# Low-rank product moved to its own PSUM banks, with the residual added on VectorE and the whole five-engine schedule re-staggered

A Trainium2 kernel in raw Bass, reviewed for correctness before it was run.

## The reference

~~~python
import numpy as np
import jax
import jax.numpy as jnp
def _softmax(x, axis=-1):
    return jax.nn.softmax(x, axis=axis)
def _gelu(x):
    return jax.nn.gelu(x, approximate=True)
def _silu(x):
    return jax.nn.silu(x)
def _sigmoid(x):
    return jax.nn.sigmoid(x)
def _layernorm(x, axis=-1, eps=1e-05):
    m = jnp.mean(x, axis=axis, keepdims=True)
    v = jnp.var(x, axis=axis, keepdims=True)
    return (x - m) / jnp.sqrt(v + eps)
def _scatter_add(tgt, idx, src, axis=0):
    return tgt.at[idx].add(src)
def _segment_sum(src, seg, n):
    return jax.ops.segment_sum(src, seg, n)
kernel_name = 'mk_cond_resid_d2_seqx_r2_7e80f1'
def setup_inputs(seed: int=0):
    np.random.seed(seed)
    _w = jnp.asarray
    def _rec_inputs():
        import jax
        import jax.numpy as jnp
        _rk = jax.random.key(seed)
        x = -7.109e-05 + 0.9999 * jax.random.normal(jax.random.fold_in(_rk, 1), (64, 128, 2048), jnp.float32)
        _lenS = 128 - jax.random.randint(jax.random.fold_in(_rk, 7), (64,), 0, max(1, 128 // 4) + 1, jnp.int32)
        _lenS2 = 128 - jax.random.randint(jax.random.fold_in(_rk, 8), (64,), 0, max(1, 128 // 4) + 1, jnp.int32)
        itok_B_0_15 = jax.random.randint(jax.random.fold_in(_rk, 11), (64,), 0, 16, jnp.int32)
        itok_B_4_50 = jax.random.randint(jax.random.fold_in(_rk, 12), (64,), 4, 51, jnp.int32)
        return (x, itok_B_0_15, itok_B_4_50)
    x, itok_B_0_15, itok_B_4_50 = _rec_inputs()
    def _L0_cond_setup():
        import jax, jax.numpy as jnp
        import numpy as np
        NUM_CONDITIONS = 16
        IN_CH = 128
        OUT_CH = 128
        B = 64
        T = 2048
        key = jax.random.key(seed)
        k_x, k_w, k_c = jax.random.split(key, 3)
        x = jax.random.normal(k_x, (B, IN_CH, T), dtype=jnp.float32)
        bound = float(np.sqrt(6.0 / IN_CH))
        weights = jax.random.uniform(k_w, (NUM_CONDITIONS, IN_CH, OUT_CH), dtype=jnp.float32, minval=-bound, maxval=bound)
        condition = jax.random.randint(k_c, (B,), 0, NUM_CONDITIONS, dtype=jnp.int64)
        return {'x': x, 'weights': weights, 'condition': condition}
    _L0_cond_all = _L0_cond_setup()
    _L0_cond_in = {k: v for k, v in _L0_cond_all.items() if k in ('weights',)}
    del _L0_cond_all
    def _L1_cond_setup():
        import jax, jax.numpy as jnp
        import numpy as np
        RANK = 16
        ALPHA = 16.0
        SCALING = ALPHA / RANK
        key = jax.random.key(seed)
        k1, k2, k3, k4 = jax.random.split(key, 4)
        batch, n_tok, d_in, d_out, n_adapters, rank = (8, 1024, 2048, 2048, 64, RANK)
        x = jax.random.normal(k1, (batch, n_tok, d_in), dtype=jnp.float32)
        A = jax.random.normal(k2, (n_adapters, d_out, rank), dtype=jnp.float32) * 0.02
        B = jax.random.normal(k3, (n_adapters, rank, d_in), dtype=jnp.float32)
        adapter_ids = jax.random.randint(k4, (batch,), 0, n_adapters, dtype=jnp.int32)
        return {'x': x, 'A': A, 'B': B, 'adapter_ids': adapter_ids}
    _L1_cond_all = _L1_cond_setup()
    _L1_cond_in = {k: v for k, v in _L1_cond_all.items() if k in ('A', 'B')}
    del _L1_cond_all
    return {'x': x, 'itok_B_0_15': itok_B_0_15, 'itok_B_4_50': itok_B_4_50, 'L0_cond_weights': _L0_cond_in['weights'], 'L1_cond_A': _L1_cond_in['A'], 'L1_cond_B': _L1_cond_in['B']}
def reference(x, itok_B_0_15, itok_B_4_50, L0_cond_weights, L1_cond_A, L1_cond_B):
    import jax
    import jax.numpy as jnp
    def _L0_cond_ref(x, weights, condition):
        import jax, jax.numpy as jnp
        import numpy as np
        NUM_CONDITIONS = 16
        IN_CH = 128
        OUT_CH = 128
        B = 64
        T = 2048
        W = weights[condition]
        return jnp.einsum('bct,bcd->bdt', x, W)
    def _L1_cond_ref(x, A, B, adapter_ids):
        import jax, jax.numpy as jnp
        import numpy as np
        RANK = 16
        ALPHA = 16.0
        SCALING = ALPHA / RANK
        B_req = B[adapter_ids]
        A_req = A[adapter_ids]
        Bx = jnp.einsum('bni,bri->bnr', x, B_req)
        out = jnp.einsum('bnr,bor->bno', Bx, A_req)
        return out * SCALING
    x = x + _L0_cond_ref(x, L0_cond_weights, itok_B_0_15)
    x = x + _L1_cond_ref(x, L1_cond_A, L1_cond_B, itok_B_4_50)
    return x
_drawn_inputs = setup_inputs
def setup_inputs(seed=0):
    import zlib
    import numpy as np
    out = dict(_drawn_inputs(seed))
    spreads = {}
    factors = {}
    for name, (base, spread) in spreads.items():
        noise = np.random.default_rng([zlib.crc32(name.encode()), seed]).standard_normal(out[name].shape)
        drawn = base * np.exp(spread * noise) if base else spread * noise
        out[name] = jnp.asarray(drawn.astype(out[name].dtype))
    for name, factor in factors.items():
        out[name] = (out[name] * factor).astype(out[name].dtype)
    return out
~~~

## The kernel before

This version passed the check below.

~~~python
from contextlib import ExitStack
import concourse.bass as bass
from concourse import mybir
F32 = mybir.dt.float32
F32R = mybir.dt.float32r
I32 = mybir.dt.int32
ALU = mybir.AluOpType
AX = mybir.AxisListType
P = 128
BATCHES, CHANNELS, TIME = 64, 128, 2048
CONDITIONS = 16
RANK = 16
HL = 2 * RANK
TILE = 32
CHUNKS = TIME // P
UNITS = 4
IN_UNIT = CHUNKS // UNITS
UNIT = IN_UNIT * P
BLOCK = 32
QUADS = P // BLOCK
JS = UNIT // BLOCK
LEAVES = (3, 0, 1, 2)
BY_ACT, BY_DVE = LEAVES[0::2], LEAVES[1::2]
BODY = 4
TURNS = BATCHES // BODY
def live(count):
    return not (isinstance(count, int) and count <= 0)
def exists(b, last):
    return not (last and b >= BODY)
def cond_lora_residual(nc, x, cond_ids, adapter_ids, weights, lora, out):
    with ExitStack() as ctx:
        def sbuf(name, shape, dtype=F32):
            return ctx.enter_context(nc.sbuf_tensor(name, shape, dtype))
        def psum(name):
            return ctx.enter_context(nc.psum_tensor(name, [P, UNIT], F32))
        def sem(name):
            return ctx.enter_context(nc.semaphore(name))
        ident = sbuf("ident", [P, P])
        spread = sbuf("spread", [P, P // RANK, RANK])
        w_all = sbuf("w_all", [P, CONDITIONS, P])
        ids = sbuf("ids", [1, 2, BATCHES], I32)
        w_first = [sbuf(f"w_first{k}", [P, P]) for k in range(2)]
        x_in = [sbuf(f"x_in{k}", [P, TIME]) for k in range(BODY)]
        x_out = [sbuf(f"x_out{k}", [P, TIME]) for k in range(BODY)]
        m_sel = [sbuf(f"m_sel{k}", [P, P]) for k in range(BODY)]
        ab_in = [sbuf(f"ab_in{k}", [P, (CHUNKS + JS) * RANK]) for k in range(BODY)]
        a_hl = [sbuf(f"a_hl{i}", [P, JS, HL], F32R) for i in range(2)]
        at_turn = sbuf("at_turn", [P, JS, BLOCK])
        at = [sbuf(f"at{i}", [P, JS, BLOCK], F32R) for i in range(2)]
        ft = [[sbuf(f"ft{i}{u}", [P, UNIT]) for u in range(UNITS)] for i in range(2)]
        z_t = sbuf("z_t", [P, P])
        g_hi = sbuf("g_hi", [P, P], F32R)
        g_lo = sbuf("g_lo", [P, P], F32R)
        f_last = psum("f_last")
        f_bank = [[psum(f"f_bank{i}{u}") for u in range(UNITS - 1)] + [f_last] for i in range(2)]
        zg_bank = psum("zg_bank")
        z_ps = zg_bank[:, 0:P]
        g_ps = zg_bank[:, P:2 * P]
        ids_in = sem("ids_in")
        w_in = sem("w_in")
        w_first_in = [sem(f"w_first_in{k}") for k in range(2)]
        first_loaded = [sem(f"first_loaded{u}") for u in range(UNITS)]
        x_loaded = [sem(f"x_loaded{k}") for k in range(BODY)]
        ab_loaded = [sem(f"ab_loaded{k}") for k in range(BODY)]
        stored = [sem(f"stored{k}") for k in range(BODY)]
        ident_zeroed = sem("ident_zeroed")
        ident_made = sem("ident_made")
        constants_made = sem("constants_made")
        m_picked = sem("m_picked")
        a_rounded = sem("a_rounded")
        a_split = sem("a_split")
        a_turned = sem("a_turned")
        at_made = sem("at_made")
        f_made = sem("f_made")
        copied = sem("copied")
        z_done = sem("z_done")
        z_joined = sem("z_joined")
        g_done = sem("g_done")
        g_rounded = sem("g_rounded")
        g_split = sem("g_split")
        low_done = sem("low_done")
        act_evacuated = sem("act_evacuated")
        dve_evacuated = sem("dve_evacuated")
        def raw_a(k):
            return ab_in[k][:, CHUNKS * RANK:].rearrange("p (j r) -> p j r", r=RANK)
        block = ctx.enter_context(nc.Block())
        @block.sync
        def _(sp):
            def adapter_of(b):
                return sp.value_load(ids[0:1, 1, bass.ds(b, 1)], min_val=0, max_val=lora.shape[0] - 1)
            def load_x(k, b):
                sp.dma_start(x_in[k][:], x[b]).then_inc(x_loaded[k], 16)
            def load_ab(k, adapter):
                sp.dma_start(ab_in[k][:], lora[adapter]).then_inc(ab_loaded[k], 16)
            sp.dma_start(ids[0:1, 0, :], cond_ids).then_inc(ids_in, 16)
            sp.dma_start(ids[0:1, 1, :], adapter_ids).then_inc(ids_in, 16)
            for u in range(UNITS):
                cols = slice(UNIT * u, UNIT * (u + 1))
                sp.dma_start(x_in[0][:, cols], x[0, :, cols]).then_inc(first_loaded[u], 16)
            sp.wait_ge(ids_in, 32)
            for k in range(2):
                cond = sp.value_load(ids[0:1, 0, k:k + 1], min_val=0, max_val=CONDITIONS - 1)
                sp.dma_start(w_first[k][:], weights[cond]).then_inc(w_first_in[k], 16)
                load_ab(k, adapter_of(k))
                if k == 0:
                    load_x(1, 1)
            sp.dma_start(w_all[:], weights.rearrange("m c d -> c m d")).then_inc(w_in, 16)
            for k in range(2, BODY):
                load_x(k, k)
                load_ab(k, adapter_of(k))
            def turn(q, last):
                for k in range(BODY):
                    b = BODY * q + k
                    if not last:
                        sp.wait_ge(f_made, UNITS * (b + 1))
                        load_x(k, b + BODY)
                        adapter = adapter_of(b + BODY)
                        sp.wait_ge(z_done, b + 1)
                        sp.wait_ge(a_split, b + 1)
                        load_ab(k, adapter)
                    if not (last and k >= BODY - 2):
                        sp.wait_ge(act_evacuated, len(BY_ACT) * (b + 1))
                        sp.wait_ge(dve_evacuated, len(BY_DVE) * (b + 1))
                        sp.dma_start(out[b], x_out[k][:]).then_inc(stored[k], 16)
            turn(0, False)
            with sp.Fori(1, TURNS - 1) as q:
                turn(q, False)
            turn(TURNS - 1, True)
            for b in (BATCHES - 2, BATCHES - 1):
                for i, u in enumerate(LEAVES):
                    cols = slice(UNIT * u, UNIT * (u + 1))
                    if u in BY_ACT:
                        sp.wait_ge(act_evacuated, len(BY_ACT) * b + i // 2 + 1)
                    else:
                        sp.wait_ge(dve_evacuated, len(BY_DVE) * b + i // 2 + 1)
                    sp.dma_start(out[b, :, cols], x_out[b % BODY][:, cols]).then_inc(stored[b % BODY], 16)
            for k in range(BODY):
                sp.wait_ge(stored[k], 16 * (TURNS if k < BODY - 2 else TURNS - 1 + UNITS))
        @block.gpsimd
        def _(pool):
            nc.gpsimd.memset(ident[:], 0.0).then_inc(ident_zeroed, 1)
            pool.wait_ge(ident_zeroed, 1)
            nc.gpsimd.affine_select(out=ident[:], in_=ident[:], compare_op=ALU.not_equal, fill=1.0, base=0,
                                    pattern=[[-1, P]], channel_multiplier=1).then_inc(ident_made, 1)
            def pick_m(k, b):
                cond = pool.value_load(ids[0:1, 0, bass.ds(b, 1)], min_val=0, max_val=CONDITIONS - 1)
                nc.gpsimd.tensor_tensor(m_sel[k][:], w_all[:, cond, :], ident[:], ALU.add).then_inc(m_picked, 1)
            def round_a(k):
                nc.gpsimd.tensor_copy(a_hl[k % 2][:, :, 0:RANK], raw_a(k)).then_inc(a_rounded, 1)
            def rest_of_a(k, b):
                pool.wait_ge(a_rounded, b + 1)
                nc.gpsimd.tensor_tensor(a_hl[k % 2][:, :, RANK:HL], raw_a(k), a_hl[k % 2][:, :, 0:RANK],
                                        ALU.subtract).then_inc(a_split, 1)
            def place_at(k):
                nc.gpsimd.tensor_copy(at[k % 2][:], at_turn[:]).then_inc(at_made, 1)
            pool.wait_ge(ids_in, 32)
            pool.wait_ge(ident_made, 1)
            for k in range(2):
                pool.wait_ge(w_first_in[k], 16)
                nc.gpsimd.tensor_tensor(m_sel[k][:], w_first[k][:], ident[:], ALU.add).then_inc(m_picked, 1)
            for k in range(2):
                pool.wait_ge(ab_loaded[k], 16)
                round_a(k)
                rest_of_a(k, k)
            pool.wait_ge(a_turned, 1)
            place_at(0)
            pool.wait_ge(w_in, 16)
            pick_m(2, 2)
            def turn(q, last):
                for k in range(BODY):
                    b = BODY * q + k
                    if exists(k + 3, last):
                        if live(UNITS * b):
                            pool.wait_ge(f_made, UNITS * b)
                        if exists(k + 2, last):
                            pool.wait_ge(a_turned, b + 1)
                            pool.wait_ge(ab_loaded[(k + 2) % BODY], 16 * (q + (k + 2) // BODY + 1))
                        pick_m((k + 3) % BODY, b + 3)
                    if exists(k + 2, last):
                        if not exists(k + 3, last):
                            pool.wait_ge(a_turned, b + 1)
                            pool.wait_ge(ab_loaded[(k + 2) % BODY], 16 * TURNS)
                        round_a((k + 2) % BODY)
                        pool.wait_ge(a_turned, b + 2)
                        if live(b):
                            pool.wait_ge(low_done, b)
                        rest_of_a((k + 2) % BODY, b + 2)
                        place_at(k + 1)
                if last:
                    pool.wait_ge(a_turned, BATCHES)
                    pool.wait_ge(low_done, BATCHES - 2)
                    place_at(BODY - 1)
            turn(0, False)
            with pool.Fori(1, TURNS - 1) as q:
                turn(q, False)
            turn(TURNS - 1, True)
        @block.scalar
        def _(act):
            def copy_unit(k, u, b):
                act.wait_ge(f_made, UNITS * b + u + 1)
                nc.scalar.copy(ft[k % 2][u][:], f_bank[k % 2][u][:]).then_inc(copied, 1)
            def evacuate(k, u):
                nc.scalar.copy(x_out[k][:, UNIT * u:UNIT * (u + 1)], f_bank[k % 2][u][:]).then_inc(act_evacuated, 1)
            for u in range(UNITS):
                copy_unit(0, u, 0)
            for u in range(UNITS - 1):
                copy_unit(1, u, 1)
            def turn(q, last):
                for k in range(BODY):
                    b = BODY * q + k
                    if live(q):
                        act.wait_ge(stored[k], 16 * q)
                    act.wait_ge(low_done, b + 1)
                    for u in BY_ACT:
                        evacuate(k, u)
                    if exists(k + 1, last):
                        copy_unit(k + 1, UNITS - 1, b + 1)
                    if exists(k + 2, last):
                        for u in range(UNITS - 1):
                            copy_unit(k + 2, u, b + 2)
            turn(0, False)
            with act.Fori(1, TURNS - 1) as q:
                turn(q, False)
            turn(TURNS - 1, True)
        @block.vector
        def _(dve):
            def evacuate(k, u):
                nc.vector.tensor_copy(x_out[k][:, UNIT * u:UNIT * (u + 1)], f_bank[k % 2][u][:]).then_inc(dve_evacuated, 1)
            def turn_a(k, b):
                dve.wait_ge(a_split, b + 1)
                if live(b):
                    dve.wait_ge(at_made, b)
                nc.vector.transpose(at_turn[:], a_hl[k % 2][:].bitcast(F32)).then_inc(a_turned, 1)
            def join_z(b):
                dve.wait_ge(z_done, b + 1)
                nc.vector.tensor_copy(z_t[:], z_ps).then_inc(z_joined, 1)
            def split_g(b):
                dve.wait_ge(g_done, b + 1)
                nc.vector.tensor_copy(g_hi[:], g_ps).then_inc(g_rounded, 1)
                dve.wait_ge(g_rounded, b + 1)
                nc.vector.tensor_tensor(g_lo[:], g_ps, g_hi[:], ALU.subtract).then_inc(g_split, 1)
            nc.vector.memset(z_ps, 0.0).then_inc(constants_made, 1)
            dve.wait_ge(ident_made, 1)
            first_halves = ident[:].rearrange("k (m t r) -> k t r m", t=TILE // RANK, r=RANK)[:, 0:1]
            nc.vector.tensor_reduce(spread[:], first_halves.to_broadcast([P, P // RANK, RANK, P // TILE]),
                                    AX.X, ALU.add).then_inc(constants_made, 1)
            turn_a(0, 0)
            join_z(0)
            split_g(0)
            def turn(q, last):
                for k in range(BODY):
                    b = BODY * q + k
                    if live(q):
                        dve.wait_ge(stored[k], 16 * q)
                    dve.wait_ge(low_done, b + 1)
                    for u in BY_DVE:
                        evacuate(k, u)
                    if exists(k + 1, last):
                        turn_a(k + 1, b + 1)
                        join_z(b + 1)
                        split_g(b + 1)
            turn(0, False)
            with dve.Fori(1, TURNS - 1) as q:
                turn(q, False)
            turn(TURNS - 1, True)
        @block.tensor
        def _(pe):
            def mix_unit(k, u, b, turns):
                k = k % BODY
                if isinstance(b, int) and b == 0:
                    pe.wait_ge(first_loaded[u], 16)
                elif u == 0:
                    pe.wait_ge(x_loaded[k], 16 * (turns - (k == 0)))
                if u == 0:
                    pe.wait_ge(m_picked, b + 1)
                before = b - 1 if u == UNITS - 1 else b - 2
                if live(before + 1):
                    if u in BY_ACT:
                        pe.wait_ge(act_evacuated, len(BY_ACT) * before + BY_ACT.index(u) + 1)
                    else:
                        pe.wait_ge(dve_evacuated, len(BY_DVE) * before + BY_DVE.index(u) + 1)
                for c in range(IN_UNIT):
                    last = nc.tensor.matmul(f_bank[k % 2][u][:, P * c:P * (c + 1)],
                                            x_in[k][:, UNIT * u + P * c:UNIT * u + P * (c + 1)], m_sel[k][:],
                                            start=(c == 0), stop=(c == IN_UNIT - 1), skip_group_check=True)
                last.then_inc(f_made, 1)
            def sum_z(k, units, b, turns):
                if units[0] == 0:
                    pe.wait_ge(ab_loaded[k % BODY], 16 * turns)
                for u in units:
                    pe.wait_ge(copied, UNITS * b + u + 1)
                    for c in range(IN_UNIT):
                        first = RANK * (IN_UNIT * u + c)
                        last = nc.tensor.matmul(z_ps[TILE * c:TILE * c + RANK, :],
                                                ab_in[k % BODY][:, first:first + RANK],
                                                ft[k % 2][u][:, P * c:P * (c + 1)],
                                                start=(u == 0), stop=(u == UNITS - 1))
                if units[-1] == UNITS - 1:
                    last.then_inc(z_done, 1)
            def spread_z(b):
                pe.wait_ge(z_joined, b + 1)
                nc.tensor.matmul(g_ps, spread[:].rearrange("k n r -> k (n r)"), z_t[:],
                                 start=True, stop=True).then_inc(g_done, 1)
            def add_low_rank(k, b):
                pe.wait_ge(at_made, b + 1)
                for made, part in ((g_rounded, g_hi), (g_split, g_lo)):
                    pe.wait_ge(made, b + 1)
                    for c in range(IN_UNIT):
                        for u in range(UNITS):
                            rows = slice(BLOCK * u, BLOCK * (u + 1))
                            js = slice(c * (P // BLOCK), (c + 1) * (P // BLOCK))
                            last = nc.tensor.matmul(f_bank[k % 2][u][:, P * c:P * (c + 1)],
                                                    at[k % 2][rows, js, :].rearrange("m j i -> m (j i)"), part[rows, :],
                                                    start=False, stop=(part is g_lo and c == IN_UNIT - 1),
                                                    skip_group_check=True)
                last.then_inc(low_done, 1)
            pe.wait_ge(ident_made, 1)
            pe.wait_ge(constants_made, 2)
            for u in range(UNITS):
                mix_unit(0, u, 0, 1)
            mix_unit(1, 0, 1, 1)
            sum_z(0, (0, 1, 2, 3), 0, 1)
            mix_unit(1, 1, 1, 1)
            spread_z(0)
            mix_unit(1, 2, 1, 1)
            def turn(q, last):
                for k in range(BODY):
                    b = BODY * q + k
                    add_low_rank(k, b)
                    if exists(k + 1, last):
                        sum_z(k + 1, (0, 1, 2), b + 1, q + (k + 1) // BODY + 1)
                        mix_unit(k + 1, 3, b + 1, q + (k + 1) // BODY + 1)
                    if exists(k + 2, last):
                        mix_unit(k + 2, 0, b + 2, q + (k + 2) // BODY + 1)
                    if exists(k + 1, last):
                        sum_z(k + 1, (3,), b + 1, q + (k + 1) // BODY + 1)
                    if exists(k + 2, last):
                        mix_unit(k + 2, 1, b + 2, q + (k + 2) // BODY + 1)
                    if exists(k + 1, last):
                        spread_z(b + 1)
                    if exists(k + 2, last):
                        mix_unit(k + 2, 2, b + 2, q + (k + 2) // BODY + 1)
            turn(0, False)
            with pe.Fori(1, TURNS - 1) as q:
                turn(q, False)
            turn(TURNS - 1, True)
_INS = ['x', 'itok_B_0_15', 'itok_B_4_50', 'L0_cond_weights']
def laid_out_b(b):
    n = b.shape[0]
    return b.reshape(n, RANK, CHUNKS, P).transpose(0, 3, 2, 1).reshape(n, P, CHUNKS * RANK)
def laid_out_a(a):
    n = a.shape[0]
    return a.reshape(n, UNITS, JS, BLOCK, RANK).transpose(0, 1, 3, 2, 4).reshape(n, P, JS * RANK)
def kernel(**inputs):
    import numpy as np
    import concourse.bacc as bacc
    from concourse.bass_utils import run_bass_kernel_spmd
    nc = bacc.Bacc("TRN2", target_bir_lowering=False, num_devices=1)
    given = {name: np.asarray(inputs[name]) for name in _INS}
    given["lora"] = np.concatenate([laid_out_b(np.asarray(inputs["L1_cond_B"])),
                                    laid_out_a(np.asarray(inputs["L1_cond_A"]))], axis=2)
    arrays, args = {}, []
    for name, a in given.items():
        if name.startswith("itok"):
            a = a.reshape(1, -1)
        a = np.ascontiguousarray(a)
        arrays[f"in_{name}"] = a
        args.append(nc.dram_tensor(f"in_{name}", a.shape, mybir.dt.from_np(a.dtype), kind="ExternalInput").ap())
    out = nc.dram_tensor("out", (BATCHES, P, TIME), F32, kind="ExternalOutput").ap()
    cond_lora_residual(nc, *args, out)
    result = run_bass_kernel_spmd(nc, [arrays], core_ids=[0])
    turned = result.results[0]["out"].reshape(BATCHES, P, CHUNKS, CHANNELS)
    return np.ascontiguousarray(turned.transpose(0, 3, 2, 1)).reshape(BATCHES, CHANNELS, TIME)
~~~

## The change

The mixed tile F = x·(W+I) no longer stays in PSUM until the LoRA product is accumulated onto it. ScalarE copies each unit of F to a four-deep SBUF buffer `ft`, which frees three rotating `f_bank`s early. The low-rank product starts fresh accumulation groups in four `low_bank`s. VectorE then forms `x_out = low_bank + ft`, so for the output units ScalarE only copies and VectorE only adds, and TensorE runs the next batch's mix ahead of the current batch's z sum and the previous batch's low-rank product.

~~~diff
--- before.py
+++ after.py
@@ -18,16 +18,17 @@
 UNIT = IN_UNIT * P
 BLOCK = 32
 QUADS = P // BLOCK
 JS = UNIT // BLOCK
-LEAVES = (3, 0, 1, 2)
-BY_ACT, BY_DVE = LEAVES[0::2], LEAVES[1::2]
+BANK_OF = (0, 1, 2, 0)
 BODY = 4
 TURNS = BATCHES // BODY
 def live(count):
     return not (isinstance(count, int) and count <= 0)
-def exists(b, last):
-    return not (last and b >= BODY)
+def exists(k, last):
+    return not (last and k >= BODY)
+def begun(b):
+    return not (isinstance(b, int) and b < 0)
 def cond_lora_residual(nc, x, cond_ids, adapter_ids, weights, lora, out):
     with ExitStack() as ctx:
         def sbuf(name, shape, dtype=F32):
             return ctx.enter_context(nc.sbuf_tensor(name, shape, dtype))
@@ -46,14 +47,14 @@
         ab_in = [sbuf(f"ab_in{k}", [P, (CHUNKS + JS) * RANK]) for k in range(BODY)]
         a_hl = [sbuf(f"a_hl{i}", [P, JS, HL], F32R) for i in range(2)]
         at_turn = sbuf("at_turn", [P, JS, BLOCK])
         at = [sbuf(f"at{i}", [P, JS, BLOCK], F32R) for i in range(2)]
-        ft = [[sbuf(f"ft{i}{u}", [P, UNIT]) for u in range(UNITS)] for i in range(2)]
+        ft = [[sbuf(f"ft{i}{u}", [P, UNIT]) for u in range(UNITS)] for i in range(BODY)]
         z_t = sbuf("z_t", [P, P])
         g_hi = sbuf("g_hi", [P, P], F32R)
         g_lo = sbuf("g_lo", [P, P], F32R)
-        f_last = psum("f_last")
-        f_bank = [[psum(f"f_bank{i}{u}") for u in range(UNITS - 1)] + [f_last] for i in range(2)]
+        f_bank = [psum(f"f_bank{i}") for i in range(max(BANK_OF) + 1)]
+        low_bank = [psum(f"low_bank{u}") for u in range(UNITS)]
         zg_bank = psum("zg_bank")
         z_ps = zg_bank[:, 0:P]
         g_ps = zg_bank[:, P:2 * P]
         ids_in = sem("ids_in")
@@ -78,10 +79,9 @@
         g_done = sem("g_done")
         g_rounded = sem("g_rounded")
         g_split = sem("g_split")
         low_done = sem("low_done")
-        act_evacuated = sem("act_evacuated")
-        dve_evacuated = sem("dve_evacuated")
+        added = sem("added")
         def raw_a(k):
             return ab_in[k][:, CHUNKS * RANK:].rearrange("p (j r) -> p j r", r=RANK)
         block = ctx.enter_context(nc.Block())
         @block.sync
@@ -113,27 +113,24 @@
                     b = BODY * q + k
                     if not last:
                         sp.wait_ge(f_made, UNITS * (b + 1))
                         load_x(k, b + BODY)
-                        adapter = adapter_of(b + BODY)
-                        sp.wait_ge(z_done, b + 1)
-                        sp.wait_ge(a_split, b + 1)
-                        load_ab(k, adapter)
-                    if not (last and k >= BODY - 2):
-                        sp.wait_ge(act_evacuated, len(BY_ACT) * (b + 1))
-                        sp.wait_ge(dve_evacuated, len(BY_DVE) * (b + 1))
-                        sp.dma_start(out[b], x_out[k][:]).then_inc(stored[k], 16)
+                    if begun(b - 1) and exists(k + BODY - 1, last):
+                        adapter = adapter_of(b + BODY - 1)
+                        sp.wait_ge(z_done, b)
+                        sp.wait_ge(a_split, b)
+                        load_ab((k - 1) % BODY, adapter)
+                    if begun(b - 2):
+                        sp.wait_ge(added, UNITS * (b - 1))
+                        sp.dma_start(out[b - 2], x_out[(k - 2) % BODY][:]).then_inc(stored[(k - 2) % BODY], 16)
             turn(0, False)
             with sp.Fori(1, TURNS - 1) as q:
                 turn(q, False)
             turn(TURNS - 1, True)
             for b in (BATCHES - 2, BATCHES - 1):
-                for i, u in enumerate(LEAVES):
+                for u in range(UNITS):
                     cols = slice(UNIT * u, UNIT * (u + 1))
-                    if u in BY_ACT:
-                        sp.wait_ge(act_evacuated, len(BY_ACT) * b + i // 2 + 1)
-                    else:
-                        sp.wait_ge(dve_evacuated, len(BY_DVE) * b + i // 2 + 1)
+                    sp.wait_ge(added, UNITS * b + u + 1)
                     sp.dma_start(out[b, :, cols], x_out[b % BODY][:, cols]).then_inc(stored[b % BODY], 16)
             for k in range(BODY):
                 sp.wait_ge(stored[k], 16 * (TURNS if k < BODY - 2 else TURNS - 1 + UNITS))
         @block.gpsimd
@@ -157,36 +154,32 @@
             pool.wait_ge(ident_made, 1)
             for k in range(2):
                 pool.wait_ge(w_first_in[k], 16)
                 nc.gpsimd.tensor_tensor(m_sel[k][:], w_first[k][:], ident[:], ALU.add).then_inc(m_picked, 1)
-            for k in range(2):
-                pool.wait_ge(ab_loaded[k], 16)
-                round_a(k)
-                rest_of_a(k, k)
-            pool.wait_ge(a_turned, 1)
-            place_at(0)
+            pool.wait_ge(ab_loaded[0], 16)
+            round_a(0)
+            rest_of_a(0, 0)
             pool.wait_ge(w_in, 16)
             pick_m(2, 2)
             def turn(q, last):
                 for k in range(BODY):
                     b = BODY * q + k
                     if exists(k + 3, last):
-                        if live(UNITS * b):
+                        if live(b):
                             pool.wait_ge(f_made, UNITS * b)
-                        if exists(k + 2, last):
-                            pool.wait_ge(a_turned, b + 1)
-                            pool.wait_ge(ab_loaded[(k + 2) % BODY], 16 * (q + (k + 2) // BODY + 1))
+                    if exists(k + 1, last):
+                        if live(b):
+                            pool.wait_ge(a_turned, b)
+                        pool.wait_ge(ab_loaded[(k + 1) % BODY], 16 * (q + (k + 1) // BODY + 1))
+                    if exists(k + 3, last):
                         pick_m((k + 3) % BODY, b + 3)
-                    if exists(k + 2, last):
-                        if not exists(k + 3, last):
-                            pool.wait_ge(a_turned, b + 1)
-                            pool.wait_ge(ab_loaded[(k + 2) % BODY], 16 * TURNS)
-                        round_a((k + 2) % BODY)
-                        pool.wait_ge(a_turned, b + 2)
-                        if live(b):
-                            pool.wait_ge(low_done, b)
-                        rest_of_a((k + 2) % BODY, b + 2)
-                        place_at(k + 1)
+                    if exists(k + 1, last):
+                        round_a((k + 1) % BODY)
+                        pool.wait_ge(a_turned, b + 1)
+                        if live(b - 1):
+                            pool.wait_ge(low_done, b - 1)
+                        rest_of_a((k + 1) % BODY, b + 1)
+                        place_at(k)
                 if last:
                     pool.wait_ge(a_turned, BATCHES)
                     pool.wait_ge(low_done, BATCHES - 2)
                     place_at(BODY - 1)
@@ -197,36 +190,30 @@
         @block.scalar
         def _(act):
             def copy_unit(k, u, b):
                 act.wait_ge(f_made, UNITS * b + u + 1)
-                nc.scalar.copy(ft[k % 2][u][:], f_bank[k % 2][u][:]).then_inc(copied, 1)
-            def evacuate(k, u):
-                nc.scalar.copy(x_out[k][:, UNIT * u:UNIT * (u + 1)], f_bank[k % 2][u][:]).then_inc(act_evacuated, 1)
-            for u in range(UNITS):
-                copy_unit(0, u, 0)
-            for u in range(UNITS - 1):
-                copy_unit(1, u, 1)
+                nc.scalar.copy(ft[k][u][:], f_bank[BANK_OF[u]][:]).then_inc(copied, 1)
             def turn(q, last):
                 for k in range(BODY):
                     b = BODY * q + k
                     if live(q):
-                        act.wait_ge(stored[k], 16 * q)
-                    act.wait_ge(low_done, b + 1)
-                    for u in BY_ACT:
-                        evacuate(k, u)
-                    if exists(k + 1, last):
-                        copy_unit(k + 1, UNITS - 1, b + 1)
-                    if exists(k + 2, last):
-                        for u in range(UNITS - 1):
-                            copy_unit(k + 2, u, b + 2)
-            turn(0, False)
-            with act.Fori(1, TURNS - 1) as q:
-                turn(q, False)
-            turn(TURNS - 1, True)
+                        act.wait_ge(added, UNITS * (b - BODY + 1))
+                    for u in range(UNITS):
+                        copy_unit(k, u, b)
+            turn(0, False)
+            with act.Fori(1, TURNS) as q:
+                turn(q, False)
         @block.vector
         def _(dve):
-            def evacuate(k, u):
-                nc.vector.tensor_copy(x_out[k][:, UNIT * u:UNIT * (u + 1)], f_bank[k % 2][u][:]).then_inc(dve_evacuated, 1)
+            def add_unit(k, u):
+                nc.vector.tensor_tensor(x_out[k][:, UNIT * u:UNIT * (u + 1)], low_bank[u][:], ft[k][u][:],
+                                        ALU.add).then_inc(added, 1)
+            def add_batch(k, b, turns):
+                if live(turns):
+                    dve.wait_ge(stored[k], 16 * turns)
+                dve.wait_ge(low_done, b + 1)
+                for u in range(UNITS):
+                    add_unit(k, u)
             def turn_a(k, b):
                 dve.wait_ge(a_split, b + 1)
                 if live(b):
                     dve.wait_ge(at_made, b)
@@ -244,22 +231,19 @@
             first_halves = ident[:].rearrange("k (m t r) -> k t r m", t=TILE // RANK, r=RANK)[:, 0:1]
             nc.vector.tensor_reduce(spread[:], first_halves.to_broadcast([P, P // RANK, RANK, P // TILE]),
                                     AX.X, ALU.add).then_inc(constants_made, 1)
             turn_a(0, 0)
-            join_z(0)
-            split_g(0)
-            def turn(q, last):
-                for k in range(BODY):
-                    b = BODY * q + k
-                    if live(q):
-                        dve.wait_ge(stored[k], 16 * q)
-                    dve.wait_ge(low_done, b + 1)
-                    for u in BY_DVE:
-                        evacuate(k, u)
+            def turn(q, last):
+                for k in range(BODY):
+                    b = BODY * q + k
+                    join_z(b)
+                    if begun(b - 1):
+                        add_batch((k - 1) % BODY, b - 1, q - (k == 0))
+                    split_g(b)
                     if exists(k + 1, last):
                         turn_a(k + 1, b + 1)
-                        join_z(b + 1)
-                        split_g(b + 1)
+                if last:
+                    add_batch(BODY - 1, BATCHES - 1, TURNS - 1)
             turn(0, False)
             with dve.Fori(1, TURNS - 1) as q:
                 turn(q, False)
             turn(TURNS - 1, True)
@@ -272,75 +256,64 @@
                 elif u == 0:
                     pe.wait_ge(x_loaded[k], 16 * (turns - (k == 0)))
                 if u == 0:
                     pe.wait_ge(m_picked, b + 1)
-                before = b - 1 if u == UNITS - 1 else b - 2
-                if live(before + 1):
-                    if u in BY_ACT:
-                        pe.wait_ge(act_evacuated, len(BY_ACT) * before + BY_ACT.index(u) + 1)
-                    else:
-                        pe.wait_ge(dve_evacuated, len(BY_DVE) * before + BY_DVE.index(u) + 1)
+                left = UNITS * (b if u == UNITS - 1 else b - 1) + (1 if u == UNITS - 1 else UNITS if u == 0 else u + 1)
+                if live(left):
+                    pe.wait_ge(copied, left)
                 for c in range(IN_UNIT):
-                    last = nc.tensor.matmul(f_bank[k % 2][u][:, P * c:P * (c + 1)],
+                    last = nc.tensor.matmul(f_bank[BANK_OF[u]][:, P * c:P * (c + 1)],
                                             x_in[k][:, UNIT * u + P * c:UNIT * u + P * (c + 1)], m_sel[k][:],
                                             start=(c == 0), stop=(c == IN_UNIT - 1), skip_group_check=True)
                 last.then_inc(f_made, 1)
-            def sum_z(k, units, b, turns):
-                if units[0] == 0:
-                    pe.wait_ge(ab_loaded[k % BODY], 16 * turns)
-                for u in units:
-                    pe.wait_ge(copied, UNITS * b + u + 1)
+            def sum_z(k, b, turns):
+                pe.wait_ge(ab_loaded[k], 16 * turns)
+                pe.wait_ge(copied, UNITS * (b + 1))
+                if live(b):
+                    pe.wait_ge(g_split, b)
+                for u in range(UNITS):
                     for c in range(IN_UNIT):
                         first = RANK * (IN_UNIT * u + c)
                         last = nc.tensor.matmul(z_ps[TILE * c:TILE * c + RANK, :],
-                                                ab_in[k % BODY][:, first:first + RANK],
-                                                ft[k % 2][u][:, P * c:P * (c + 1)],
+                                                ab_in[k][:, first:first + RANK],
+                                                ft[k][u][:, P * c:P * (c + 1)],
                                                 start=(u == 0), stop=(u == UNITS - 1))
-                if units[-1] == UNITS - 1:
-                    last.then_inc(z_done, 1)
+                last.then_inc(z_done, 1)
             def spread_z(b):
                 pe.wait_ge(z_joined, b + 1)
                 nc.tensor.matmul(g_ps, spread[:].rearrange("k n r -> k (n r)"), z_t[:],
                                  start=True, stop=True).then_inc(g_done, 1)
             def add_low_rank(k, b):
                 pe.wait_ge(at_made, b + 1)
+                if live(b):
+                    pe.wait_ge(added, UNITS * b)
                 for made, part in ((g_rounded, g_hi), (g_split, g_lo)):
                     pe.wait_ge(made, b + 1)
                     for c in range(IN_UNIT):
                         for u in range(UNITS):
                             rows = slice(BLOCK * u, BLOCK * (u + 1))
                             js = slice(c * (P // BLOCK), (c + 1) * (P // BLOCK))
-                            last = nc.tensor.matmul(f_bank[k % 2][u][:, P * c:P * (c + 1)],
+                            last = nc.tensor.matmul(low_bank[u][:, P * c:P * (c + 1)],
                                                     at[k % 2][rows, js, :].rearrange("m j i -> m (j i)"), part[rows, :],
-                                                    start=False, stop=(part is g_lo and c == IN_UNIT - 1),
+                                                    start=(part is g_hi and c == 0), stop=(part is g_lo and c == IN_UNIT - 1),
                                                     skip_group_check=True)
                 last.then_inc(low_done, 1)
             pe.wait_ge(ident_made, 1)
             pe.wait_ge(constants_made, 2)
             for u in range(UNITS):
                 mix_unit(0, u, 0, 1)
-            mix_unit(1, 0, 1, 1)
-            sum_z(0, (0, 1, 2, 3), 0, 1)
-            mix_unit(1, 1, 1, 1)
-            spread_z(0)
-            mix_unit(1, 2, 1, 1)
-            def turn(q, last):
-                for k in range(BODY):
-                    b = BODY * q + k
-                    add_low_rank(k, b)
+            def turn(q, last):
+                for k in range(BODY):
+                    b = BODY * q + k
                     if exists(k + 1, last):
-                        sum_z(k + 1, (0, 1, 2), b + 1, q + (k + 1) // BODY + 1)
-                        mix_unit(k + 1, 3, b + 1, q + (k + 1) // BODY + 1)
-                    if exists(k + 2, last):
-                        mix_unit(k + 2, 0, b + 2, q + (k + 2) // BODY + 1)
-                    if exists(k + 1, last):
-                        sum_z(k + 1, (3,), b + 1, q + (k + 1) // BODY + 1)
-                    if exists(k + 2, last):
-                        mix_unit(k + 2, 1, b + 2, q + (k + 2) // BODY + 1)
-                    if exists(k + 1, last):
-                        spread_z(b + 1)
-                    if exists(k + 2, last):
-                        mix_unit(k + 2, 2, b + 2, q + (k + 2) // BODY + 1)
+                        for u in range(UNITS):
+                            mix_unit(k + 1, u, b + 1, q + (k + 1) // BODY + 1)
+                    sum_z(k, b, q + 1)
+                    if begun(b - 1):
+                        add_low_rank((k - 1) % BODY, b - 1)
+                    spread_z(b)
+                if last:
+                    add_low_rank(BODY - 1, BATCHES - 1)
             turn(0, False)
             with pe.Fori(1, TURNS - 1) as q:
                 turn(q, False)
             turn(TURNS - 1, True)
~~~

## The check

The check is the build for the chip, then a run in the instruction-level simulator with its race detector on. The run must end, and the outputs must be finite and agree with the reference within bounds. The ways it can end:

A. it passes
B. a data race: two accesses to the same memory (SBUF, PSUM or DRAM) that nothing orders, a PSUM bank conflict among them
C. a semaphore race: a wait that different increments can meet, or an increment or clear that is not ordered with a wait and can change what the wait sees
D. deadlock or hang: instructions wait on each other for ever, whether the build finds the cycle, the simulator stops, or the run times out
E. NaN or inf turns up in an output or on the way
F. wrong values: finite, but they differ from the reference by more than the check allows
G. a read of memory that was never written or still holds another tile's data, or an access out of bounds
H. the build refuses the kernel: no space, an operand or instruction that the hardware rules do not allow, or a check of the builder such as low-precision accumulation
I. the chip stops the program with an error

## The review, before the run

**F banks.** `BANK_OF = (0, 1, 2, 0)`: units 0 and 3 share bank 0. ScalarE's copy of (b, u) brings `copied` to 4b+u+1.
- In `mix_unit`, `left` is 4b for u=0, which is unit 3 of b−1 copied.
- It is 4b−2 and 4b−1 for u=1 and u=2, which is the same unit of b−1 copied.
- It is 4b+1 for u=3, which is unit 0 of the same batch copied.
- For batch 0 the values are 0, −2, −1 and 1, so only u=3 waits.

Each value names the bank's last reader.

**Low banks.** `add_low_rank(b)` waits `added >= 4b`, so all four adds of b−1 are finished. `start=(part is g_hi and c == 0)` clears the bank's written bits over all four quadrants. Columns c=1..3 of the high pass then overwrite and the low pass accumulates. The PSUM page of the Trainium skill gives exactly this rule. Row tile u writes only bank u, and all 512 columns are written before `low_done`. There are 3+4+1 = 8 banks, which fits.

**z/g bank.** `sum_z(b)` waits `g_split >= b`, so `split_g(b-1)` has left the bank. `spread_z(b)` waits `z_joined >= b+1`. The next access to `g_ps` is VectorE's, after `g_done`. No bank overlap remains. The memset zeros on partitions 16–31 of each quadrant survive, because a start clears bits, not data.

**ft.** ScalarE rewrites slot k for b after `added >= 4(b-3)`, so the adds of b−4 are done. Those followed `low_done`, which follows `sum_z(b-4)` in PE order. VectorE's read of `ft` is ordered by copied → `sum_z` → `low_done`.

**g_hi, g_lo, z_t.** `split_g(b)` comes after `add_batch(b-1)`, which waited `low_done >= b`, so PE has finished reading g of b−1. `join_z(b)` follows `split_g(b-1)`, whose `g_done` wait covers PE's read of `z_t`.

**A path.**
- `round_a(b+1)` waits `a_turned >= b`, so `a_hl` is free.
- `place_at(b)` waits `a_turned >= b+1` and `low_done >= b-1`, so `at[b%2]` is free.
- `turn_a(b+1)` waits `at_made >= b+1`, so `at_turn` is free.
- The tail waits for 64 and 62 before the last `place_at`.

**DMA slots.**
- `load_ab((k-1)%4)` for b+3 waits z_done and a_split at b. It runs for b=1..60 and loads 4..63.
- `load_x` waits `f_made >= 4(b+1)`.
- Stores in the turns cover 0..61, then 62 and 63 go in quarters. The totals 16·16 and 16·(15+4) match the final waits.
- `add_batch` waits `stored[k] >= 16*turns`. The `q - (k == 0)` correction is right for slot 3. At q=1 it waits for 0, which is harmless because `x_out[3]` has not been used. At the tail it waits 240, covering the store of 59 issued at SP step 61.

**Deadlock.**
- PE step b needs VectorE's `split_g(b-1)` from step b−1, `place_at(b-1)` from Pool step b−1, and x from SP step b−3. It also needs VectorE's `join_z(b)`, which waits only on the `sum_z(b)` already issued.
- Pool step b−1 needs `turn_a(b-1)`, the end of VectorE step b−2.
- SP step b needs the adds of b−2, made in VectorE step b−1.
- ScalarE for b+1 needs the adds of b−3, made in VectorE step b−2.

No edge points forward. The first trips also resolve: `turn_a(0)` precedes the loop, and Pool step 0 supplies `a_split`=2 and `at_made`=1.

**Semaphores.** `copied` and `added` each have one incrementing engine and end at 256. ScalarE's `Fori(1, TURNS)` plus turn 0 gives 16 turns.

**Numerics, operands and space.** The fp32 copy is exact. The add takes one PSUM and one SBUF input, and VectorE allows one PSUM tensor input. SBUF use is about 130 KiB per partition. `out[b - 2]` and `ids[...b+3]` stay in range.

The least trusted place is bank 0, shared by units 0 and 3, together with the `left` formula that guards it. The numbers hold there.

Chances: A 90%, B 3%, C 2%, D 2%, E 0.5%, F 1%, G 0.5%, H 1%, I 0%.

Forecast: A

## The result

The version passed the check. It also gave the right result on a Trainium2 chip.

## Why

The check passed and the chip gave the right result. What follows explains this from the code. Every altered version below is not run.

**Shared bank 0.** `BANK_OF = (0, 1, 2, 0)` puts units 0 and 3 of a batch in one PSUM bank, so unit 3 overwrites unit 0 of the same batch. The line `left = UNITS * (b if u == UNITS - 1 else b - 1) + (1 if u == UNITS - 1 else UNITS if u == 0 else u + 1)` makes unit 3 wait for 4b+1 copies, which includes unit 0 of batch b. Unit 0 waits for 4b, which includes unit 3 of batch b−1. With the plain rule 4(b−1)+u+1 for every unit, unit 3 would wait for only 4b and unit 0 for only 4b−3. Both could then write bank 0 before ScalarE had copied it.

**Depth of `ft`.** In step b, TensorE issues `mix_unit(k + 1, u, b + 1, ...)` first, then `sum_z(k, b, q + 1)`, then `add_low_rank((k - 1) % BODY, b - 1)`. Unit 3 of batch b+1 waits for ScalarE's copy of unit 0. ScalarE's copies for batch b+1 wait, through `act.wait_ge(added, UNITS * (b - BODY + 1))`, for the adds of batch b−3. From TensorE those adds need the low-rank product of b−3 and, through `join_z` before them in VectorE's order, `sum_z` of b−2; TensorE issued both in step b−2.

With a depth of two and a matching wait, ScalarE would wait for the adds of b−1. Those need `add_low_rank` of b−1, which stands in step b behind the blocked `mix_unit`. The result would be a deadlock. The move from `range(2)` to `range(BODY)` therefore does more than add overlap.

**The z/g bank.** In the old order `add_low_rank` ran before the next `sum_z`, and its wait on `g_split` kept TensorE out of the bank while VectorE read `g_ps`. In the new order `sum_z(b)` comes before `add_low_rank` of b−1, so that protection is gone. The added `pe.wait_ge(g_split, b)` restores it. Without it, TensorE could write z while VectorE was still reading g of b−1 in the same bank.

**Accumulation in `low_bank`.** The old product used `start=False` because the F matmuls had opened the group. The new banks hold no F, so the group opens with `start=(part is g_hi and c == 0)`. That one start clears the bank's written bits. The other high columns then overwrite, and the low pass adds.

Keeping `start=False` would have added each batch onto the previous one. A start at every c of the high pass would also be wrong. The last start would clear the bits of the first three column blocks, and the low pass would overwrite their high part. The PSUM page of the Trainium skill gives the rule: a start clears bits over the whole bank in the quadrants written.

**Reuse of `low_bank` and `x_out`.** `pe.wait_ge(added, UNITS * b)` holds TensorE until all four adds of the previous batch have read the banks. `dve.wait_ge(stored[k], 16 * turns)` guards `x_out`. The argument `q - (k == 0)` is needed because at k=0 the add belongs to slot 3 of the previous turn. Passing plain q would make batch 3 wait for a store of slot 3 that follows its own add, which is a deadlock.

**VectorE's read of `ft`.** No direct wait on `copied` stands before `add_unit`. The order comes through `sum_z`, which waits `copied >= 4(b+1)`, and then `low_done`, which TensorE raises later.

**Not settled.** No run with a wait removed is shown. The runs therefore do not say which waits are necessary and which are already implied by others. It says nothing of speed either.

## On a chip

The check counts a PSUM bank conflict as a data race and reported none. Whether it would find every overlap that real timing could bring is not shown. The PSUM page of the Trainium skill says that two engines on the same quadrant of one bank at once raise an error and can corrupt data. The chip gave the right result here, but the number of runs is not shown. That the ordering holds at other timings rests on the waits in the code.

## The review in hindsight

The review chose the right letter. The deciding steps were the values for `left`, above all "4b+1 for u=3, which is unit 0 of the same batch copied", and the deadlock step "ScalarE for b+1 needs the adds of b−3, made in VectorE step b−2". It also saw that `sum_z` now carries its own wait on `g_split`.

There is one real gap. "No edge points forward" was stated after an incomplete list of edges. Among the edges left out are these:
- Pool step b waits `f_made >= 4b`, from TensorE step b−2. It also waits for the `ab_loaded` of batch b+1, issued in SP step b−2.
- SP step b waits `z_done` and `a_split` at b, from TensorE step b−1 and Pool step b−2. Its `f_made` wait is met in TensorE step b−1.
- VectorE step b waits for the store of batch b−5, issued in SP step b−3.

All of these point backward. The other unlisted waits, such as TensorE's on `m_picked` and `ab_loaded`, Pool's on `low_done`, and VectorE's on TensorE and Pool within the same step, close no cycle either, so the conclusion stands.

## What to carry to other kernels

When a schedule is re-staggered, list the waits that were only implied by the old program order, and check that each moved instruction now carries its own, as `sum_z` does with `g_split`, or that the order is still implied by other waits, as for VectorE's read of `ft`. When two pieces of data share a bank, write down the last access by another engine before each access and turn it into a semaphore number. When an accumulation moves to a new PSUM bank, check which matmul now opens the group. Check the buffer depth against the program order of every engine on the path that frees the buffer; here VectorE frees `ft`, but TensorE's order decides when it can.
